# A change to a kernel

A Trainium2 kernel in Tile. Each change is traced through the code before it is run; then its result is given, and at the end why.

## The inputs

From the reference program:

~~~python
kernel_name = 'mk_seq_preln_d1_jaxref_r8_a25073'
_drawn_inputs = setup_inputs
def setup_inputs(seed: int=0):
    np.random.seed(seed)
    _w = jnp.asarray
    def _L0_attn_setup():
        import jax, jax.numpy as jnp
        import numpy as np
        N_HEADS = 16
        N_KV_HEADS = 4
        HEAD_DIM = 128
        D_MODEL = 256
        SINK = 4
        WINDOW = 32
        B, T = (2, 256)
        def _sink_window_mask(t: int) -> jnp.ndarray:
            pos = jnp.arange(t)
            q = pos[:, None]
            k = pos[None, :]
            return (k <= q) & ((k < SINK) | (k >= q - WINDOW + 1))
        def _masked_softmax(scores: jnp.ndarray, mask: jnp.ndarray) -> jnp.ndarray:
            floor = jnp.finfo(scores.dtype).min
            ms = jnp.where(mask, scores, floor)
            row_max = jnp.max(ms, axis=-1, keepdims=True)
            row_max = jnp.where(jnp.isfinite(row_max), row_max, jnp.zeros_like(row_max))
            ex = jnp.exp(ms - row_max) * mask.astype(scores.dtype)
            denom = jnp.maximum(jnp.sum(ex, axis=-1, keepdims=True), 1e-09)
            return ex / denom
        key = jax.random.key(seed)
        k0, k1, k2, k3, k4 = jax.random.split(key, 5)
        s = 1.0 / np.sqrt(D_MODEL)
        return {'x': jax.random.normal(k0, (B, T, D_MODEL), dtype=jnp.float32), 'wq': jax.random.normal(k1, (N_HEADS * HEAD_DIM, D_MODEL), dtype=jnp.float32) * s, 'wk': jax.random.normal(k2, (N_KV_HEADS * HEAD_DIM, D_MODEL), dtype=jnp.float32) * s, 'wv': jax.random.normal(k3, (N_KV_HEADS * HEAD_DIM, D_MODEL), dtype=jnp.float32) * s, 'wo': jax.random.normal(k4, (D_MODEL, N_HEADS * HEAD_DIM), dtype=jnp.float32) * s}
    _L0_attn_in = _L0_attn_setup()
    def _L0_ffn_setup():
        import jax, jax.numpy as jnp
        import numpy as np
        QMAX = 127.0
        QMIN = -128.0
        key = jax.random.key(seed)
        k1, k2, k3 = jax.random.split(key, 3)
        B, N, D, O = (4, 512, 256, 256)
        x = jax.random.normal(k1, (B, N, D), dtype=jnp.float32)
        weight = jax.random.normal(k2, (O, D), dtype=jnp.float32)
        bias = jax.random.normal(k3, (O,), dtype=jnp.float32)
        return {'x': x, 'weight': weight, 'bias': bias}
    _L0_ffn_in = _L0_ffn_setup()
    _d = {'L0_attn_x': _L0_attn_in['x'], 'L0_attn_wq': _L0_attn_in['wq'], 'L0_attn_wk': _L0_attn_in['wk'], 'L0_attn_wv': _L0_attn_in['wv'], 'L0_attn_wo': _L0_attn_in['wo'], 'L0_ffn_weight': _L0_ffn_in['weight'], 'L0_ffn_bias': _L0_ffn_in['bias']}
    _x0 = _d['L0_attn_x']
    _d['L0_attn_x'] = jax.random.normal(jax.random.fold_in(jax.random.key(seed), 1), (16, 256, 256), dtype=_x0.dtype)
    del _x0
    return _d
def setup_inputs(seed=0):
    import zlib
    import numpy as np
    out = dict(_drawn_inputs(seed))
    spreads = {}
    factors = {}
    for name, (base, spread) in spreads.items():
        noise = np.random.default_rng([zlib.crc32(name.encode()), seed]).standard_normal(out[name].shape)
        drawn = base * np.exp(spread * noise) if base else spread * noise
        out[name] = jnp.asarray(drawn.astype(out[name].dtype))
    for name, factor in factors.items():
        out[name] = (out[name] * factor).astype(out[name].dtype)
    return out
~~~

## The kernel

This version passes the check below.

~~~python
import math
from contextlib import ExitStack
import concourse.bass as bass
import concourse.tile as tile
from concourse import mybir
from concourse._compat import with_exitstack
from concourse.masks import make_identity
FP = mybir.dt.float32
BF = mybir.dt.bfloat16
AF = mybir.ActivationFunctionType
ALU = mybir.AluOpType
AX = mybir.AxisListType
NEG = -3.0e38
MAGIC = 12582912.0
LN_EPS = 1e-5
def in_written_order(tc):
    last = {}
    for ins in tc.nc.cur_bb.bb.instructions:
        if ins.engine in last:
            tc.add_manual_dep(
                ins, last[ins.engine].name,
                mybir.DependencyInfo(mybir.DependencyClass.NoSync, mybir.DependencyReason.DATA),
                reason="written order",
            )
        last[ins.engine] = ins
@with_exitstack
def kernel_body(
    ctx: ExitStack,
    tc: tile.TileContext,
    x: bass.AP,
    wqT: bass.AP,
    wkT: bass.AP,
    wvT: bass.AP,
    woT: bass.AP,
    wf: bass.AP,
    bias: bass.AP,
    out: bass.AP,
):
    nc = tc.nc
    pe, dve, act, pool, sp = nc.tensor, nc.vector, nc.scalar, nc.gpsimd, nc.sync
    B, T, DM = x.shape
    P = 128
    D = 128
    H = wqT.shape[1] // D
    G = wkT.shape[1] // D
    HG = H // G
    NC = DM // P
    NT = T // P
    SINK, WIN = 4, 32
    assert T == 2 * P and DM == 2 * P and HG == 4
    QB = 32
    NBLK = P // QB
    SB = T // QB
    NK = SINK + 2 * QB
    assert WIN == QB and HG * QB == P
    SCALE = 1.0 / math.sqrt(D)
    const = ctx.enter_context(tc.tile_pool(name="const", bufs=1))
    xp = ctx.enter_context(tc.tile_pool(name="xp", bufs=4))
    p1 = ctx.enter_context(tc.tile_pool(name="p1", bufs=1))
    p2 = ctx.enter_context(tc.tile_pool(name="p2", bufs=2))
    p3 = ctx.enter_context(tc.tile_pool(name="p3", bufs=3))
    ps_s = ctx.enter_context(tc.tile_pool(name="ps_s", bufs=1, space=bass.MemoryType.PSUM))
    ps_t = ctx.enter_context(tc.tile_pool(name="ps_t", bufs=1, space=bass.MemoryType.PSUM))
    ps_y = ctx.enter_context(tc.tile_pool(name="ps_y", bufs=1, space=bass.MemoryType.PSUM))
    ps_q = ctx.enter_context(tc.tile_pool(name="ps_q", bufs=1, space=bass.MemoryType.PSUM))
    ps_m = ctx.enter_context(tc.tile_pool(name="ps_m", bufs=2, space=bass.MemoryType.PSUM))
    x_v = x.rearrange("n (t p) d -> n p t d", p=P)
    out_v = out.rearrange("n (t p) d -> n p t d", p=P)
    xts = {}
    def load_x(n):
        if n < B:
            xts[n] = xp.tile([P, NT, DM], FP, tag="x", name=f"x_{n}")
            sp.dma_start(xts[n], x_v[n])
    xts[0] = xp.tile([P, NT, DM], FP, tag="x", name="x_0")
    for t in range(NT):
        sp.dma_start(xts[0][:, t], x_v[0, :, t])
    wv_sb = const.tile([P, NC, G * D], FP, name="wv_sb")
    sp.dma_start(wv_sb, wvT.rearrange("(c p) n -> p c n", p=P))
    wk_sb = const.tile([P, NC, G * D], FP, name="wk_sb")
    sp.dma_start(wk_sb, wkT.rearrange("(c p) n -> p c n", p=P))
    wq_sb = const.tile([P, NC, H * D], FP, name="wq_sb")
    wqT_v = wqT.rearrange("(c p) n -> p c n", p=P)
    for g in range(G):
        sl = slice(g * HG * D, (g + 1) * HG * D)
        sp.dma_start(wq_sb[:, :, sl], wqT_v[:, :, sl])
    load_x(1)
    wo_sb = const.tile([P, H, DM], FP, name="wo_sb")
    wf_sb = p1.tile([P, NC, DM], FP, name="wf_sb")
    bias_bc = const.tile([P, DM], FP, name="bias_bc")
    def other_loads():
        woT_v = woT.rearrange("(h p) n -> p h n", p=P)
        for g in range(G):
            sp.dma_start(wo_sb[:, g * HG : (g + 1) * HG, :], woT_v[:, g * HG : (g + 1) * HG, :])
        sp.dma_start(wf_sb, wf.rearrange("(c p) d -> p c d", p=P))
        sp.dma_start(bias_bc, bias.partition_broadcast(P))
    ident = const.tile([P, P], FP, name="ident")
    make_identity(nc, ident)
    ident16 = const.tile([P, P], BF, name="ident16")
    ones = const.tile([P, P], FP, name="ones")
    masks = const.tile([P, NT, NBLK, NK], FP, name="masks")
    half = const.tile([P, NT], FP, name="half")
    pool.memset(half, -0.5)
    root = const.tile([P, 1], FP, name="root")
    pool.memset(root, 0.5)
    floor = const.tile([P, NBLK], FP, name="floor")
    pool.memset(floor, 1e-9)
    magic = const.tile([P, 1], FP, name="magic")
    pool.memset(magic, MAGIC)
    def keep(ap, base, cm, step):
        pool.affine_select(
            out=ap, in_=ap, compare_op=ALU.is_ge, fill=NEG, base=base,
            pattern=[[step, ap.shape[1]]], channel_multiplier=cm,
        )
    def mask_steps():
        def build(b):
            pool.memset(masks[:, 0, b, :], 0.0)
            if b < 2:
                pool.memset(masks[:, 0, b, 0:SINK], NEG)
            if b == 0:
                pool.memset(masks[:, 0, b, SINK : SINK + QB], NEG)
            for h in range(HG):
                m = masks[h * QB : (h + 1) * QB, 0, b, :]
                keep(m[:, SINK:], QB, 1, -1)
                if b == 1:
                    keep(m[:, 2 * SINK :], SINK - 1, -1, 1)
                elif b == 2:
                    keep(m[:, SINK:], -1, -1, 1)
        def others():
            like = masks[:, 0, 2:3, :]
            pool.tensor_copy(masks[:, 0, 3:, :], like)
            pool.tensor_copy(masks[:, 1], like.to_broadcast([P, NBLK, NK]))
            pool.tensor_copy(ident16, ident)
            pool.memset(ones, 1.0)
        return [lambda b=b: build(b) for b in (2, 0, 1)] + [others]
    def statistics(src, tiles, tag, eng=pool):
        st = p2.tile([P, NT, nc.vector.BN_STATS_DIM], FP, tag="st", name=f"st_{tag}")
        mv = p3.tile([P, NT, nc.vector.BN_AGGR_DIM], FP, tag="mv", name=f"mv_{tag}")
        for j in tiles:
            dve.bn_stats(st[:, j, :], src[:, j, :])
        for j in tiles:
            dve.bn_aggr(mv[:, j, :], st[:, j, :])
        js = slice(tiles[0], tiles[-1] + 1)
        eng.tensor_scalar(mv[:, js, 1], mv[:, js, 1], LN_EPS, None, ALU.add)
        pool.tensor_tensor(mv[:, js, 1], mv[:, js, 1], half[:, js], ALU.pow)
        return mv
    def standardise(dst, src, mv, tiles):
        for j in tiles:
            dve.tensor_scalar(dst[:, j, :], src[:, j, :], mv[:, j, 0:1], mv[:, j, 1:2], ALU.subtract, ALU.mult)
    wqfT = const.tile([P, NC, DM], BF, name="wqfT")
    wsc_bc = const.tile([P, DM], FP, name="wsc_bc")
    def ffn_weight_steps():
        ws = p1.tile([P, NC], FP, name="ws")
        wq16 = p1.tile([P, NC, DM], BF, name="wq16")
        diag = p1.tile([P, NC, P], FP, name="diag")
        wr = p1.tile([P, NC], FP, name="wr")
        def scales():
            dve.tensor_reduce(ws, wf_sb, AX.X, ALU.max, apply_absolute_value=True)
            dve.tensor_scalar(ws, ws, 1e-8, 1.0 / 127.0, ALU.max, ALU.mult)
            dve.reciprocal(wr, ws)
        def quantise():
            for c in range(NC):
                dve.tensor_scalar(wf_sb[:, c, :], wf_sb[:, c, :], wr[:, c : c + 1], MAGIC, ALU.mult, ALU.add)
            pool.tensor_scalar(wf_sb, wf_sb, MAGIC + 127.0, MAGIC - 128.0, ALU.min, ALU.max)
        def diagonals():
            for c in range(NC):
                dve.tensor_scalar_mul(diag[:, c, :], ident, ws[:, c : c + 1])
        def narrow():
            dve.tensor_scalar_add(wq16, wf_sb, -MAGIC)
        def turn():
            for c in range(NC):
                pt = ps_m.tile([P, NC, P], BF, tag="m", name=f"wt_{c}")
                for o in range(NC):
                    pe.transpose(pt[:, o, :], wq16[:, o, c * P : (c + 1) * P], ident16)
                act.copy(wqfT[:, c, :], pt.rearrange("p o n -> p (o n)"))
        def spread_scales():
            pw = ps_m.tile([P, DM], FP, tag="m", name="pw")
            for c in range(NC):
                pe.matmul(pw[:, c * P : (c + 1) * P], ones, diag[:, c, :], start=True, stop=True)
            act.copy(wsc_bc, pw)
        return [scales, quantise, diagonals, narrow, turn, spread_scales]
    REGION = {2: (0, 0), 6: (0, 1), 1: (0, 2), 7: (0, 3), 4: (1, 0), 5: (1, 1), 3: (1, 2)}
    def y_banks(name):
        return [ps_y.tile([P, NBLK, P], FP, tag=f"y{k}", name=f"{name}_{k}") for k in range(2)]
    def region(p, i):
        return p[REGION[i][0]][:, REGION[i][1]]
    def fast_queries(n, h=0):
        return n > 0 and (n, h) != (B - 1, H - 2)
    def fast_output(n):
        return 0 < n < B - 1
    def left_sums(s, a11, a12, a21, a22):
        pool.tensor_add(s[0], a21, a22)
        pool.tensor_sub(s[1], s[0], a11)
        pool.tensor_sub(s[2], a11, a21)
        pool.tensor_sub(s[3], a12, s[1])
    def right_sums(t, b11, b12, b21, b22):
        pool.tensor_sub(t[0], b12, b11)
        pool.tensor_sub(t[1], b22, t[0])
        pool.tensor_sub(t[2], b22, b12)
        pool.tensor_sub(t[3], b21, t[1])
    def products(p, factors, order=(1, 2, 6, 7, 4, 5, 3)):
        a, sa, b, sb = factors
        pairs = {
            1: (a[0][0], b[0][0]), 2: (a[0][1], b[1][0]), 6: (sa[1], sb[1]), 7: (sa[2], sb[2]),
            4: (a[1][1], sb[3]), 5: (sa[0], sb[0]), 3: (sa[3], b[1][1]),
        }
        for i in order:
            yield region(p, i), *pairs[i]
    SMALL_FIRST = (4, 5, 3, 1, 2, 6, 7)
    turn_of = [0]
    def q_bank(other, name):
        return ps_q.tile([P, NBLK, P], FP, tag=f"q{turn_of[0] ^ other}", name=name)
    def banks_of_chunk(name):
        p = [ps_m.tile([P, NBLK, P], FP, tag="m", name=f"{name}_0"), q_bank(0, f"{name}_1")]
        turn_of[0] ^= 1
        return p
    def combine(eng, p, p1, c11_u, v, c12, c21_c22):
        u = c11_u[:, 1]
        def like(x, to):
            return x if to.ndim == x.ndim else x.rearrange("p ... (k i) -> p ... k i", i=to.shape[-1])
        def two(x, to):
            return like(x.unsqueeze(1).to_broadcast([P, 2, D]), to)
        eng.tensor_add(c11_u, like(p[0][:, 0:2], c11_u), two(p1, c11_u))
        eng.tensor_add(v, like(region(p, 7), v), u)
        eng.tensor_add(c21_c22, like(p[1][:, 0:2], c21_c22), v.unsqueeze(1).to_broadcast(c21_c22.shape))
        eng.tensor_add(c12, like(region(p, 5), c12), u)
        eng.tensor_add(c12, like(region(p, 3), c12), c12)
    class Products:
        def __init__(self, p, tag, to):
            self.p, self.tag, self.to, self.p1 = p, tag, to, None
        def first(self):
            self.p1 = p3.tile([P, D], FP, tag="p1", name=f"p1_{self.tag}")
            act.copy(self.p1, region(self.p, 1))
        def both_banks(self):
            copies = [p2.tile([P, 4 - j, P], FP, tag=f"b{j}", name=f"b{j}_{self.tag}") for j in range(2)]
            for k in (1, 0):
                act.copy(copies[k], self.p[k][:, 0 : 4 - k])
            self.p = copies
            self.p1 = region(self.p, 1)
        def combine(self, eng):
            combine(eng, self.p, self.p1, *self.to)
    xns, xnT, qt, kt, vw, xn_sums, mvs = {}, {}, {}, {}, {}, {}, {}
    wq_sums = const.tile([P, G, 4, 2, D], FP, name="wq_sums")
    keys_late = {}
    wk_sums = const.tile([P, 4, 2, D], FP, name="wk_sums")
    wv_sums = const.tile([P, 4, 2, D], FP, name="wv_sums")
    def weight_sums(w, sums):
        w = w.rearrange("p c (j e d) -> p c j e d", j=2, e=2)
        left_sums([sums[:, i] for i in range(4)], *(w[:, c, :, e] for e in range(2) for c in range(NC)))
    def factors(n, w, sums, pair):
        a = [[w[:, c, (2 * pair + e) * D : (2 * pair + e + 1) * D] for c in range(NC)] for e in range(2)]
        return (
            a, [sums[:, i, pair % 2] for i in range(4)],
            xn_blocks(n), [xn_sums[n][:, i] for i in range(4)],
        )
    def xn_blocks(n):
        return [[xnT[n][:, c, j * P : (j + 1) * P] for j in range(NT)] for c in range(NC)]
    def norm_steps(n):
        def stats():
            mvs[n] = statistics(xts[n], range(NT), f"a{n}")
        def norm():
            xns[n] = p1.tile([P, NT, DM], FP, tag="xn", name=f"xn_{n}")
            standardise(xns[n], xts[n], mvs.pop(n), range(NT))
        return [stats, norm]
    def turned(n):
        xnT[n] = p2.tile([P, NC, T], FP, tag="xnT", name=f"xnT_{n}")
        pt = ps_m.tile([P, NC, T], FP, tag="m", name=f"xt_{n}")
        for c in range(NC):
            for j in range(NT):
                pe.transpose(pt[:, c, j * P : (j + 1) * P], xns[n][:, j, c * P : (c + 1) * P], ident)
        dve.tensor_copy(xnT[n], pt)
        if fast_queries(n):
            xn_sums[n] = p2.tile([P, 4, P], FP, tag="xs4", name=f"xs4_{n}")
            b = xn_blocks(n)
            right_sums([xn_sums[n][:, i] for i in range(4)], *b[0], *b[1])
    def first_sequence():
        n = 0
        mv = [statistics(xts[n], [j], f"a{n}_{j}", dve) for j in range(NT)]
        xns[n] = p1.tile([P, NT, DM], FP, tag="xn", name=f"xn_{n}")
        xnT[n] = p2.tile([P, NC, T], FP, tag="xnT", name=f"xnT_{n}")
        for j in range(NT):
            standardise(xns[n], xts[n], mv[j], [j])
        for j in range(NT):
            pt = ps_m.tile([P, NC, P], FP, tag="m", name=f"xt_{n}_{j}")
            for c in range(NC):
                pe.transpose(pt[:, c], xns[n][:, j, c * P : (c + 1) * P], ident)
            (act.copy, dve.tensor_copy)[j](xnT[n][:, :, j * P : (j + 1) * P], pt)
    def keys_to(n, g, kb):
        k = p2.tile([P, 2, SB, NK], FP, tag="kt", name=f"kt_{n}_{g}")
        for e in range(2):
            kt[n, g + e] = k[:, e]
        dve.tensor_copy(k[:, :, :, SINK + QB :], kb)
        dve.tensor_copy(k[:, :, 1:, SINK : SINK + QB], kb[:, :, 0 : SB - 1, :])
        act.copy(k[:, :, 0, SINK : SINK + QB], kb[:, :, 0, :])
        act.copy(k[:, :, :, 0:SINK], kb[:, :, 0, 0:SINK].unsqueeze(2).to_broadcast([P, 2, SB, SINK]))
    def values_to(w, v, tiles):
        if 0 in tiles:
            sp.dma_start(w[0:SINK], v[0:SINK, 0].unsqueeze(1).to_broadcast([SINK, SB, 2 * D]))
            sp.dma_start(w[SINK : SINK + QB, 0, :], v[0:QB, 0])
            sp.dma_start(w[SINK : SINK + QB, NBLK, :], v[P - QB : P, 0])
        for t in tiles:
            sp.dma_start(w[SINK + QB : NK, t * NBLK, :], v[0:QB, t])
            for k in range(1, NBLK):
                sp.dma_start(w[SINK:NK, t * NBLK + k, :], v[(k - 1) * QB : (k + 1) * QB, t])
    def plain_keys(n, g):
        pk = ps_m.tile([P, 2, T], FP, tag="m", name=f"pk_{n}_{g}")
        for e in range(2):
            for c in range(NC):
                pe.matmul(
                    pk[:, e, :], wk_sb[:, c, (g + e) * D : (g + e + 1) * D], xnT[n][:, c, :],
                    start=(c == 0), stop=(c == NC - 1),
                )
        return lambda: keys_to(n, g, pk.rearrange("p e (k i) -> p e k i", i=QB))
    def plain_values(n, t):
        pv = ps_m.tile([P, G * D], FP, tag="m", name=f"pv_{n}_{t}")
        for c in range(NC):
            pe.matmul(
                pv, xnT[n][:, c, t * P : (t + 1) * P], wv_sb[:, c, :],
                start=(c == 0), stop=(c == NC - 1),
            )
        def rest():
            v = p2.tile([P, 3, 2, D], FP, tag="vt", name=f"vt_{n}_{t}")
            act.copy(v[:, 0:2].rearrange("p j e d -> p (j e d)"), pv)
            for p in range(2):
                if t == 0:
                    vw[n, p] = p3.tile([NK, SB, 2 * D], FP, tag="vw", name=f"vw_{n}_{p}")
                plain_values_to(vw[n, p], v[:, p].rearrange("p e d -> p (e d)"), t)
        return rest
    def plain_values_to(w, v, t):
        if t == 0:
            sp.dma_start(w[0:SINK], v[0:SINK].unsqueeze(1).to_broadcast([SINK, SB, 2 * D]))
            sp.dma_start(w[SINK : SINK + QB, 0, :], v[0:QB])
            sp.dma_start(w[SINK : SINK + QB, NBLK, :], v[P - QB : P])
        sp.dma_start(w[SINK + QB : NK, t * NBLK, :], v[0:QB])
        for k in range(1, NBLK):
            sp.dma_start(w[SINK:NK, t * NBLK + k, :], v[(k - 1) * QB : (k + 1) * QB])
    def keys(n, pair):
        p = banks_of_chunk(f"pk_{n}_{pair}")
        for to, left, right in products(p, factors(n, wk_sb, wk_sums, pair), SMALL_FIRST):
            pe.matmul(to, left, right, start=True, stop=True)
        k = p1.tile([P, 2, 3, D], FP, tag="ktmp", name=f"ktmp_{n}_{pair}")
        kb = k[:, :, 0:2].rearrange("p e j (k i) -> p e (j k) i", i=QB)
        rest = lambda: keys_to(n, 2 * pair, kb)
        keys_late[rest] = 1 + pair
        return Products(p, f"k_{n}_{pair}", (k[:, 0, 0:3:2], k[:, 1, 2], k[:, 0, 1], k[:, 1, 0:2])), rest
    def values(n, pair):
        p = banks_of_chunk(f"pv_{n}_{pair}")
        for to, left, right in products(p, factors(n, wv_sb, wv_sums, pair), SMALL_FIRST):
            pe.matmul(to, right, left, start=True, stop=True)
        v = p2.tile([P, 3, 2, D], FP, tag="vt", name=f"vt_{n}_{pair}")
        w = vw[n, pair] = p3.tile([NK, SB, 2 * D], FP, tag="vw", name=f"vw_{n}_{pair}")
        return Products(p, f"v_{n}_{pair}", (v[:, 0:3:2, 0], v[:, 2, 1], v[:, 1, 0], v[:, 0:2, 1])), (
            lambda: values_to(w, v.rearrange("p j e d -> p j (e d)"), range(NT))
        )
    def queries(n, h):
        g, hh = divmod(h, HG)
        if hh == 0:
            qt[n, g] = p2.tile([P, NT + 1, NBLK, HG, QB], FP, tag="qt", name=f"qt_{n}_{g}")
        q = qt[n, g]
        if fast_queries(n, h):
            p = [q_bank(k, f"pq_{n}_{h}_{k}") for k in range(2)]
            for to, left, right in products(p, factors(n, wq_sb, wq_sums[:, g], h // 2)):
                pe.matmul(to, left, right, start=True, stop=True)
            return Products(
                p, f"q_{n}_{h}", (q[:, 0:3:2, :, hh], q[:, 2, :, hh + 1], q[:, 1, :, hh], q[:, 0:2, :, hh + 1])
            )
        if hh == 0:
            pq = q_bank(0, f"pq_{n}_{h}")
            pq = pq.rearrange("p (e j) i -> p e (j i)", e=2)
        else:
            pq = ps_m.tile([P, 2, T], FP, tag="m", name=f"pq_{n}_{h}")
        for e in range(2):
            for c in range(NC):
                pe.matmul(
                    pq[:, e], wq_sb[:, c, (h + e) * D : (h + e + 1) * D], xnT[n][:, c, :],
                    start=(c == 0), stop=(c == NC - 1),
                )
        to = q[:, 0:NT, :, hh : hh + 2, :].rearrange("p t k h i -> p h (t k) i")
        return lambda: act.copy(to, pq.rearrange("p h (k i) -> p h k i", i=QB))
    ss, ads, oTs, pys, o_sums = {}, {}, {}, {}, {}
    wo_sums = const.tile([P, 4, H // 2, D], FP, name="wo_sums")
    def scores_and_turned(u, w):
        if u:
            n, g, t = u
            pss = ps_s.tile([P, NBLK, NK], FP, tag="s", name=f"pss_{n}_{g}_{t}")
        if w:
            sw = ss.pop(w)
            ptd = ps_t.tile([NK, NBLK * P], FP, tag="t", name=f"ptd_{w[0]}_{w[1]}_{w[2]}")
        for k in range(NBLK):
            if u:
                pe.matmul(
                    pss[:, k, :], qt[n, g][:, t, k].rearrange("p h i -> p (h i)"),
                    kt[n, g][:, t * NBLK + k, :], start=True, stop=True,
                )
            if w:
                pe.transpose(ptd[:, k * P : (k + 1) * P], sw[:, k, :], ident)
        if w:
            ad = ads[w] = p2.tile([NK, NBLK * P], FP, tag="ad", name=f"ad_{w[0]}_{w[1]}_{w[2]}")
            act.copy(ad, ptd)
        if u:
            s = ss[u] = p3.tile([P, NBLK, NK], FP, tag="sc", name=f"s_{n}_{g}_{t}")
            dve.scalar_tensor_tensor(s, pss, SCALE, masks[:, t], ALU.mult, ALU.add)
            nmax = p3.tile([P, NBLK], FP, tag="nmax", name=f"nmax_{n}_{g}_{t}")
            dve.tensor_reduce(nmax, s, AX.X, ALU.max, negate=True)
        return nmax if u else None
    def exponentials(n, g, t, nmax):
        s = ss[n, g, t]
        sm = p3.tile([P, NBLK], FP, tag="sm", name=f"sm_{n}_{g}_{t}")
        for k in range(NBLK):
            act.activation(
                s[:, k, :], s[:, k, :], AF.Exp, bias=nmax[:, k : k + 1], scale=1.0,
                accum_out=sm[:, k : k + 1],
            )
        return sm
    def normalised(n, g, t, sm):
        dve.tensor_tensor(sm, sm, floor, ALU.max)
        dve.reciprocal(sm, sm)
        s = ss[n, g, t]
        dve.tensor_mul(s, s, sm.unsqueeze(2).to_broadcast([P, NBLK, NK]))
    def times_values(n, g, t):
        ad = ads.pop((n, g, t))
        po = ps_m.tile([P, NBLK, HG, QB], FP, tag="m", name=f"po_{n}_{g}_{t}")
        for k in range(NBLK):
            pe.matmul(
                po[:, k].rearrange("p h i -> p (h i)"), vw[n, g // 2][:, t * NBLK + k, g % 2 * D : (g % 2 + 1) * D],
                ad[:, k * P : (k + 1) * P], start=True, stop=True,
            )
        def rest():
            if t == 0:
                oTs[n, g] = p2.tile([P, NT, HG, P], FP, tag="oT", name=f"oT_{n}_{g}")
            o = oTs[n, g]
            step = HG // 2 if (n, g, t) == units[-1] else HG
            for h in range(0, HG, step):
                hs = slice(h, h + step)
                act.copy(o[:, t, hs].rearrange("p h (k i) -> p k h i", i=QB), po[:, :, hs])
            if t == 1 and fast_output(n):
                s = o_sums[n, g] = p2.tile([P, 4, 2, P], FP, tag="os", name=f"os_{n}_{g}")
                left_sums([s[:, i] for i in range(4)], *(o[:, j, p : p + 2] for j in range(NT) for p in (0, 2)))
        return rest
    def wo_half(g, p, half):
        h = g * HG + 2 * p
        return wo_sb[:, h : h + 2, half * D : (half + 1) * D]
    def output_weight_sums(g):
        t = [wo_sums[:, i, 2 * g : 2 * g + 2] for i in range(4)]
        right_sums(t, *(wo_half(g, p, half) for p in range(2) for half in range(2)))
    def projected(n, g, t, heads=range(HG)):
        if (g, t, heads[0]) == (0, 0, 0):
            pys[n] = y_banks(f"py_{n}")
        py, o = pys[n][t][:, 0:2].rearrange("p i d -> p (i d)"), oTs[n, g]
        last = n == B - 1
        if last and g == heads[0] == 0:
            pe.matmul(py, ident, xts[n][:, t, :], start=True, stop=False)
        for hh in heads:
            h = g * HG + hh
            pe.matmul(py, o[:, t, hh, :], wo_sb[:, h, :], start=(h == 0 and not last), stop=(h == H - 1))
        if g == G - 1 and not last:
            return lambda: dve.tensor_add(xts[n][:, t, :], xts[n][:, t, :], py)
    def projected_fast(n, g, part):
        if (g, part) == (0, 0):
            pys[n] = y_banks(f"py_{n}")
        py, o, s = pys[n], oTs[n, g], o_sums[n, g]
        t = [wo_sums[:, i, 2 * g : 2 * g + 2] for i in range(4)]
        for i, left, right in (
            ((1, o[:, 0, 0:2], wo_half(g, 0, 0)), (2, o[:, 0, 2:4], wo_half(g, 1, 0)), (4, o[:, 1, 2:4], t[3])),
            ((6, s[:, 1], t[1]), (7, s[:, 2], t[2]), (5, s[:, 0], t[0]), (3, s[:, 3], wo_half(g, 1, 1))),
        )[part]:
            for e in range(2):
                pe.matmul(
                    region(py, i), left[:, e], right[:, e],
                    start=(g == 0 and e == 0 and i in (1, 4)), stop=(g == G - 1 and e == 1 and i in (7, 3)),
                )
        if (g, part) == (G - 1, 1):
            f = p1.tile([P, 6, D], FP, tag="pc", name=f"pc_{n}")
            sums = Products(py, f"y_{n}", (f[:, 0:5:4], f[:, 5], f[:, 1], f[:, 2:4]))
            def rest():
                sums.first()
                sums.combine(dve)
                xt = xts[n].rearrange("p t (i d) -> p (t i) d", d=D)
                pool.tensor_add(xt, xt, f[:, 0:4])
            return rest
    def ffn_steps(n):
        xt = xts[n]
        tiles, tag = range(NT), f"{n}"
        h = p1.tile([P, NT, DM], FP, tag="h", name=f"h_{tag}")
        h16 = p1.tile([P, NT, DM], BF, tag="h16", name=f"h16_{tag}")
        xs = p2.tile([P, NT], FP, tag="xs", name=f"xs_{tag}")
        hT = p1.tile([P, NT, NC, P], BF, tag="hT", name=f"hT_{tag}")
        y = p1.tile([P, NT, DM], FP, tag="yo", name=f"y_{tag}")
        got = []
        def stats():
            got.append(statistics(xt, tiles, f"f{tag}"))
        def norm():
            standardise(h, xt, got[0], tiles)
            dve.tensor_reduce(xs, h, AX.X, ALU.max, apply_absolute_value=True)
            dve.tensor_scalar(xs, xs, 1.0 / 127.0, 1e-12, ALU.mult, ALU.max)
            pool.tensor_add(xt, xt, bias_bc.unsqueeze(1).to_broadcast([P, NT, DM]))
        def quantise():
            xr = p2.tile([P, NT], FP, tag="xr", name=f"xr_{tag}")
            dve.reciprocal(xr, xs)
            for j in tiles:
                dve.scalar_tensor_tensor(
                    h[:, j, :], h[:, j, :], xr[:, j : j + 1], magic.to_broadcast([P, DM]), ALU.mult, ALU.add
                )
            pool.tensor_scalar(h, h, MAGIC + 127.0, MAGIC - 128.0, ALU.min, ALU.max)
            pool.tensor_scalar(h16, h, MAGIC, None, ALU.subtract)
        def turn():
            sp.dma_start_transpose(
                hT.rearrange("p j c t -> p (j c) t"), h16.rearrange("p j d -> p (j d)")
            )
        def linear():
            pa = ps_m.tile([P, NT, DM], FP, tag="m", name=f"pa_{tag}")
            for j in tiles:
                for c in range(NC):
                    pe.matmul(
                        pa[:, j, :], hT[:, j, c], wqfT[:, c, :],
                        start=(c == 0), stop=(c == NC - 1),
                    )
            for j in tiles:
                dve.scalar_tensor_tensor(y[:, j, :], pa[:, j, :], xs[:, j : j + 1], wsc_bc, ALU.mult, ALU.mult)
            pool.tensor_add(y, y, xt)
            sp.dma_start(out_v[n], y)
        return [stats, norm, quantise, turn, linear]
    def last_steps(j):
        n, tag = B - 1, f"last_{j}"
        py = pys[n][j][:, 0:2].rearrange("p i d -> p (i d)")
        d = p1.tile([P, 2, 3, D], FP, tag="ktmp", name=f"d_{tag}")[:, 0, 0:2].rearrange("p i d -> p (i d)")
        x2 = p1.tile([P, 6, D], FP, tag="pc", name=f"x2_{tag}")[:, 0:2].rearrange("p i d -> p (i d)")
        y = p1.tile([P, NT, DM], FP, tag="xn", name=f"y_{tag}")[:, 0]
        mv = p2.tile([P, nc.vector.BN_AGGR_DIM], FP, tag="mv2", name=f"mv_{tag}")
        top, by, xs, least = (p2.tile([P, 1], FP, tag=k, name=f"{k}_{tag}") for k in ("top", "by", "xs1", "least"))
        hT = p1.tile([P, NT, NC, P], BF, tag="hT", name=f"hT_{tag}")[:, 0]
        def stats():
            st = p2.tile([P, nc.vector.BN_STATS_DIM], FP, tag="st2", name=f"st_{tag}")
            dve.bn_stats(st, py)
            dve.bn_aggr(mv, st)
            pool.tensor_scalar(least, mv[:, 1:2], LN_EPS, 1e-24, ALU.add, ALU.mult)
            pool.tensor_tensor(least, least, root, ALU.pow)
            pool.tensor_scalar(mv[:, 1:2], mv[:, 1:2], LN_EPS, None, ALU.add)
            pool.tensor_tensor(mv[:, 1:2], mv[:, 1:2], half[:, 0:1], ALU.pow)
            dve.tensor_scalar(d, py, mv[:, 0:1], None, ALU.subtract)
            dve.tensor_reduce(top, d, AX.X, ALU.max, apply_absolute_value=True)
            act.copy(x2, py)
        def quantise():
            dve.tensor_scalar(top, top, 1.0 / 127.0, least, ALU.mult, ALU.max)
            dve.reciprocal(by, top)
            pool.tensor_mul(xs, top, mv[:, 1:2])
            pool.tensor_add(x2, x2, bias_bc)
            for c in range(NC):
                k = d[:, c * P : (c + 1) * P]
                dve.tensor_scalar(k, k, by, MAGIC, ALU.mult, ALU.add)
                dve.tensor_scalar(k, k, MAGIC + 127.0, MAGIC - 128.0, ALU.min, ALU.max)
        def turn():
            for c in range(NC):
                pt = (ps_s, ps_t)[c].tile([P, P], FP, tag="st"[c], name=f"ht_{tag}_{c}")
                pe.transpose(pt, d[:, c * P : (c + 1) * P], ident)
                dve.tensor_scalar(hT[:, c], pt, MAGIC, None, ALU.subtract)
        def linear():
            pa = ps_m.tile([P, DM], FP, tag="m", name=f"pa_{tag}")
            for c in range(NC):
                pe.matmul(pa, hT[:, c], wqfT[:, c, :], start=(c == 0), stop=(c == NC - 1))
            dve.scalar_tensor_tensor(y, pa, xs, wsc_bc, ALU.mult, ALU.mult)
            dve.tensor_add(y, y, x2)
            sp.dma_start(out_v[n, :, j], y)
        return [stats, quantise, turn, linear]
    units = [(n, g, t) for n in range(B) for g in range(G) for t in range(NT)]
    units[-3], units[-2] = units[-2], units[-3]
    PER = G * NT
    LAST = ((3, 3), (4, 5), (5, 5), (6, 6), (6, 7), (7, 7), (8, 8), (9, 9))
    chunks, early, asked, shares, small = {}, {}, {}, {}, {}
    def at(slot, f, what=small):
        what.setdefault(slot, []).append(f)
    for n in range(B):
        q = (-3, -2, -1, 0, 1, 2, 3, 4)
        if n == 0:
            q = (-1, -1, 0, 0, 1, 1, 2, 4)
            for slot, f in (
                (-1, lambda: plain_values(0, 0)), (-1, lambda: plain_keys(0, 0)),
                (0, lambda: plain_values(0, 1)), (2, lambda: plain_keys(0, 2)),
            ):
                at(slot, f, early)
        else:
            for slot, f, pair in ((-5, values, 0), (-3, keys, 0), (-1, keys, 1), (1, values, 1)):
                at(n * PER + slot, lambda f=f, n=n, pair=pair: f(n, pair), chunks)
        for slot, h in zip(q, range(0, H, 2)):
            at(n * PER + slot, (n, h), asked)
    for n in range(1, B):
        first = n * PER - 9
        for slot, f in zip((first, first + 1), (0, 1)):
            at(max(slot, f), lambda n=n, f=f: norm_steps(n)[f]())
        at(max(first + 2, 2), lambda n=n: turned(n))
        at(max(first - 5, 0), lambda n=n: n > 1 and load_x(n))
    for i, (n, g, t) in enumerate(units):
        if n == 0:
            at(i + 3, lambda u=(n, g, t): projected(*u), shares)
        elif n == B - 1:
            for slot, heads in zip(LAST[i % PER], ((0, 1), (2, 3))):
                at(slot + i - i % PER, lambda u=(n, g, t, heads): projected(*u), shares)
        elif t == 1:
            for part in range(2):
                at(i + 2 + part, lambda u=(n, g, part): projected_fast(*u), shares)
    at(0, lambda: weight_sums(wv_sb, wv_sums))
    at(1, lambda: weight_sums(wk_sb, wk_sums))
    for g in range(G):
        at((2, 3, 4, 6)[g], lambda g=g: weight_sums(wq_sb[:, :, g * HG * D : (g + 1) * HG * D], wq_sums[:, g]))
        at(7 + g, lambda g=g: output_weight_sums(g))
    at(0, other_loads)
    for slot, f in zip((3, 4, 7, 8, 10, 11), ffn_weight_steps()):
        at(slot, f)
    steps = {}
    for n in range(B - 1):
        done = (n + 1) * PER + 2
        for k, slot in enumerate((1, 2, 3, 4, 5)):
            def step(n=n, k=k):
                if k == 0:
                    steps[n] = ffn_steps(n)
                steps[n][k]()
            at(done + slot, step)
    warm = ps_m.tile([P, P], FP, tag="m", name="warm")
    for _ in range(17):
        pe.transpose(warm, ident, ident)
    junk = const.tile([P, NT], FP, name="junk")
    act.copy(junk, half)
    first_sequence()
    for f in mask_steps():
        f()
    for f in early.pop(-1):
        f()()
    for u in asked.pop(-1):
        queries(*u)()
    for f in early[0]:
        f()()
    def get(i):
        return units[i] if 0 <= i < len(units) else None
    waiting, later = None, {}
    for i in range(len(units) + 2):
        u, w = get(i), get(i - 1)
        chunk = chunks.pop(i, [None])[0]
        nmax = scores_and_turned(u, w)
        if waiting:
            waiting.first()
        shared = shares.pop(i, [])
        combined = []
        for k, f in enumerate(shared):
            combined.append(f())
            if i > len(units) and k == 0:
                tail[3]()
        if u:
            sm = exponentials(*u, nmax)
        if waiting:
            waiting.combine(dve)
        waiting = None
        rests = [f() for f in early.pop(i, []) if i]
        if not shared or i >= (B - 1) * PER:
            rests += [queries(n, h) for n, h in asked.get(i, []) if not fast_queries(n, h)]
            asked[i] = [u for u in asked.get(i, []) if fast_queries(*u)]
        values_out = times_values(*w) if w else None
        if chunk:
            chunk, chunk_rest = chunk()
            chunk.both_banks()
        for f in rests:
            f()
        if u:
            normalised(*u, sm)
        if w:
            values_out()
        for f in later.pop(i, []):
            f()
        for n, h in asked.pop(i, []):
            f = queries(n, h)
            if fast_queries(n, h):
                waiting = f
            else:
                f()
        if chunk:
            chunk.combine(pool)
            if chunk_rest in keys_late:
                at(i + keys_late[chunk_rest], chunk_rest, later)
            else:
                chunk_rest()
        for f in combined:
            if f:
                f()
        if i == len(units) - 1:
            tail = last_steps(0)
            for f in tail[:2]:
                f()
        for f in small.pop(i, []):
            f()
        if i == len(units):
            tail[2]()
    for f in last_steps(1):
        f()
    in_written_order(tc)
def kernel(
    L0_attn_x, L0_attn_wq, L0_attn_wk, L0_attn_wv, L0_attn_wo, L0_ffn_weight, L0_ffn_bias
):
    import numpy as np
    import concourse.bacc as bacc
    from concourse.bass_utils import run_bass_kernel_spmd
    ins = {
        "x": L0_attn_x,
        "wqT": np.asarray(L0_attn_wq).T,
        "wkT": np.asarray(L0_attn_wk).T,
        "wvT": np.asarray(L0_attn_wv).T,
        "woT": np.asarray(L0_attn_wo).T,
        "wf": L0_ffn_weight,
        "bias": L0_ffn_bias,
    }
    nc = bacc.Bacc("TRN2", target_bir_lowering=False, num_devices=1)
    arrays, args = {}, []
    for name, a in ins.items():
        a = np.ascontiguousarray(a)
        arrays[f"in_{name}_dram"] = a
        args.append(
            nc.dram_tensor(f"in_{name}_dram", a.shape, mybir.dt.from_np(a.dtype), kind="ExternalInput").ap()
        )
    args.append(nc.dram_tensor("out_dram", L0_attn_x.shape, FP, kind="ExternalOutput").ap())
    with tile.TileContext(nc) as tc:
        kernel_body(tc, *args)
    r = run_bass_kernel_spmd(nc, [arrays], core_ids=[0])
    return r.results[0]["out_dram"]
~~~

## The check

Each version is built for the chip and then run in the instruction-level simulator with its race detector on. The run must end, and the outputs must be finite and agree with the reference within bounds. A version can fail by a data race, a semaphore race, a deadlock, NaN or inf, wrong values, a read of memory that it has not written, or a refusal by the build. The simulator fills memory that was never written with NaN and refuses most reads of bytes that still belong to an earlier tile. Tile gives a tile its slot at its first write; tiles of one tag take their slots in the order in which the code first writes them, while other ready work may be reordered; a deadlock over slots is found when the kernel is built.

## Change 1, to the kernel above

~~~diff
--- before.py
+++ after.py
@@ -55,7 +55,7 @@
     assert WIN == QB and HG * QB == P
     SCALE = 1.0 / math.sqrt(D)
     const = ctx.enter_context(tc.tile_pool(name="const", bufs=1))
-    xp = ctx.enter_context(tc.tile_pool(name="xp", bufs=4))
+    xp = ctx.enter_context(tc.tile_pool(name="xp", bufs=2))
     p1 = ctx.enter_context(tc.tile_pool(name="p1", bufs=1))
     p2 = ctx.enter_context(tc.tile_pool(name="p2", bufs=2))
     p3 = ctx.enter_context(tc.tile_pool(name="p3", bufs=3))
@@ -614,6 +614,15 @@
                     steps[n] = ffn_steps(n)
                 steps[n][k]()
             at(done + slot, step)
+    pl = [const.tile([P, 2, NBLK, P], mybir.dt.uint16, name=f"pl_{k}") for k in range(1)]
+    dve.memset(pl[0], 0)
+    sx = const.tile([P, NBLK, NK], FP, name="sx")
+    dve.memset(sx, 1.5)
+    act.copy(pl[0][:, :, :, 0:NK].rearrange("p h b k -> p b k h"), sx.bitcast(mybir.dt.uint16).rearrange("p b (k h) -> p b k h", h=2))
+    zz = const.tile([P, 2, NBLK, P], mybir.dt.uint16, name="zz")
+    [sp.dma_start(zz[:, a].rearrange("(r h) b k -> r h (b k)", h=2), pl[0][a*64:(a+1)*64].rearrange("r h b k -> r h (b k)")) for a in range(2)]
+    adx = const.tile([P, 2, NBLK, 64], FP, name="adx")
+    sp.dma_start_transpose(adx.bitcast(mybir.dt.uint16).rearrange("p a b c -> p (a b) c"), zz.rearrange("p a b c -> p (a b c)"))
     warm = ps_m.tile([P, P], FP, tag="m", name="warm")
     for _ in range(17):
         pe.transpose(warm, ident, ident)
~~~

### Trace

1. The hunks, in order.
   - `xp` goes from `bufs=4` to `bufs=2`. It holds only tag `x`, [128, 2, 256] fp32, 2048 B per slot.
   - Before `warm`, four `const` tiles are added: `pl_0` and `zz` (uint16 [128,2,4,128]), `sx` (fp32 [128,4,68]) and `adx` (fp32 [128,2,4,64]). Two DVE memsets, one ScalarE copy, two SP DMAs and one SP DMA transpose are added with them. No PSUM tag changes.

2. Space, in bytes per partition.
   - The new tiles take 2048 + 1088 + 2048 + 2048 = 7232, and `xp` gives back 4096.
   - Old `const` is 88608 with small tiles rounded to 32: 16384 each for wq_sb, wo_sb, wq_sums and wo_sums; 4096 each for wv_sb, wk_sb, wk_sums and wv_sums; 6688 for the rest. With the new tiles it is 95840.
   - `xp` is 4096.
   - `p1` is 18496 (wf_sb, wq16, diag, ws, wr 4160; xn 2048; ktmp 3072; pc 3072; h 2048; h16 1024; hT 1024; yo 2048).
   - `p2` is 2 × 31808 = 63616, led by qt 6144, kt 4352, oT and os 4096 each, and vt 3072.
   - `p3` is 3 × 9888 = 29664, led by vw 8192 and sc 1088.
   - The sum is 211712. The Trainium skill's SBUF page leaves about 208 KiB. It fits by about 1,100, so no refusal for space follows.

3. Do the added operands hold bytes before they are read? `dve.memset(pl[0], 0)` covers all of `pl_0`. `sx` bitcast to uint16 is [128,4,136], split as k=68, h=2, and the destination view is p b k h = 128,4,68,2, so the shapes match. ScalarE copying small uint16 values in SBUF is harmless to the outputs.

4. The DMA into `zz` uses `zz[:, a].rearrange("(r h) b k -> r h (b k)", h=2)`. Here r steps two partitions and h one, on a non-leading dim. The Trainium skill's DMA page warns that such an SBUF pattern builds and runs but mis-addresses on silicon, since only dim 0 supplies partitions. Taken flat, a=0 and a=1 fill all 128 partitions of both halves of `zz`. The printed lines do not show which reading the simulator takes, so this stays a possible fault, met only in a run.

5. The transpose reads `zz` as [128, 1024] uint16 and writes `adx` as [128, 8, 128]. The dtype is 2-byte, it issues from SP and the destination is SBUF, which is the form `turn` uses on `hT`. Both transposing users sit on SP, so there is one stream. Nothing reads `adx`, so values are unaffected.

6. Now `bufs=2`. How long does each x tile live?
   - `load_x(n)` is placed at `max(first - 5, 0)` with `first = n*PER - 9`, so slot 8n−14. For n=2 that is slot 2; for n=8, slot 50; for n=15, slot 106.
   - For n < 15, the last reads of x_n lie in `ffn_steps(n)`: `done = 8(n+1)+2`, and `linear` at done+5 issues `pool.tensor_add(y, y, xt)`. For n=0 the slots are 11 to 15.
   - x_0 and x_1 take the two slots before the loop. x_2 is first written by `sp.dma_start(xts[n], x_v[n])` at i=2, and needs x_0's slot, free only after i=15.

7. Is that only a delay? The reads of x_2 come early: `norm_steps(2)[0]` is at slot 16−9 = 7, where `dve.bn_stats(st[:, j, :], src[:, j, :])` reads x_2. The reads of x_0 that must precede the release include DVE work at slots 11 and 12, `statistics(xt, tiles, ...)` and `standardise(h, xt, ...)`. `in_written_order(tc)` chains every instruction to its predecessor on the same engine, so these cannot move ahead of the slot 7 `bn_stats`.

8. The cycle therefore closes: the x_2 DMA waits for x_0's release; the release waits for `bn_stats` and `standardise` on x_0 at i=11 and 12; those stand behind `bn_stats` on x_2 at i=7 on DVE; that waits for the x_2 DMA.
   Could x_2 take x_1's slot instead? x_1 is read until slot 23, so that is later still.

9. SP gives a second cycle. The x_2 load at i=2 precedes, in SP's written order, `sp.dma_start_transpose` of ffn 0 at i=14. `linear` at 15 needs its `hT`, and the release of x_0 needs `linear`. Was this open with four slots? There x_4, at slot 18, is the first to reuse x_0, after slot 15, so the old depth closes it.

10. Ranking. The x slot cycle is forced on every schedule, because both DVE and SP are held to written order, and it should be found while slots are assigned in the build. The doubtful `zz` pattern would matter only afterwards. The forecast is a deadlock over the two slots of tag `x`, first at x_2.

Verdict before the run: it deadlocks (chance of passing: 3 in 100).

### Result

The version deadlocked.

~~~text
DeadlockException: Deadlock detected!
Tile x_2_467 (needed by I-468, InstDMACopy from kernel.py::73) is waiting for a slot of tag 'x' of pool 'xp' (bufs=2); all of that tag's slots are held by x_0_85, x_1_97.
Tile pq_1_6_0_844 (needed by I-846, InstMatmult from kernel.py::362) is waiting for a slot of tag 'q1' of pool 'ps_q' (bufs=1); all of that tag's slots are held by pq_1_4_0_775.
If the tiles on a line above must be live at the same time, raise bufs= for their tag or give some of them another tag.
  line 726, in kernel: with tile.TileContext(nc) as tc:
~~~

## Trying a fix

Steps 6 to 9 found it: `x_2_467` waits while `x_0_85` and `x_1_97` hold tag `x`. Three slots still close the cycle at x_3, so a repair needs four. Step 2's total would become 215808, about 3,000 above the limit; two scratch tiles can share existing slots to make room.

~~~diff
--- before.py
+++ after.py
@@ -56,5 +56,5 @@
     SCALE = 1.0 / math.sqrt(D)
     const = ctx.enter_context(tc.tile_pool(name="const", bufs=1))
-    xp = ctx.enter_context(tc.tile_pool(name="xp", bufs=2))
+    xp = ctx.enter_context(tc.tile_pool(name="xp", bufs=4))
     p1 = ctx.enter_context(tc.tile_pool(name="p1", bufs=1))
     p2 = ctx.enter_context(tc.tile_pool(name="p2", bufs=2))
@@ -620,7 +620,7 @@
     dve.memset(sx, 1.5)
     act.copy(pl[0][:, :, :, 0:NK].rearrange("p h b k -> p b k h"), sx.bitcast(mybir.dt.uint16).rearrange("p b (k h) -> p b k h", h=2))
-    zz = const.tile([P, 2, NBLK, P], mybir.dt.uint16, name="zz")
+    zz = p1.tile([P, 2, NBLK, P], mybir.dt.uint16, tag="yo", name="zz")
     [sp.dma_start(zz[:, a].rearrange("(r h) b k -> r h (b k)", h=2), pl[0][a*64:(a+1)*64].rearrange("r h b k -> r h (b k)")) for a in range(2)]
-    adx = const.tile([P, 2, NBLK, 64], FP, name="adx")
+    adx = p1.tile([P, 2, NBLK, 64], FP, tag="h", name="adx")
     sp.dma_start_transpose(adx.bitcast(mybir.dt.uint16).rearrange("p a b c -> p (a b) c"), zz.rearrange("p a b c -> p (a b c)"))
     warm = ps_m.tile([P, P], FP, tag="m", name="warm")
~~~

With four slots, x_4 loads at slot 18, after x_0's last read at slot 15. `zz` and `adx` fit tags `yo` and `h` at 2048 bytes each and finish before ffn 0 writes those tags, so the total stays 211712, about 1,100 under the limit. The remaining doubt is step 4's pattern: if later dims stay inside a partition, half of `zz` is unwritten when the transpose reads it. Chance of passing: 80 in 100.

The patched version was refused by the build.

~~~text
ValueError: I-134: the build refuses the DMA traced at kernel.py:623. Dim 1 of its destination access pattern on zz_133, [[2048, 64], [1024, 2], [1, 512]] ([step, count] in elements), steps 1 partition, but only dim 0's step may select partitions of SB. Step partitions in dim 0 only: reorder the other side of the copy instead, or issue one DMA for each step of dim 1.
  line 728, in kernel: r = run_bass_kernel_spmd(nc, [arrays], core_ids=[0])
~~~

### A second try, on top of the first

The slot deadlock no longer shows; the build now reports the fault that step 4 left open and the first patch did not touch. In the destination on `zz_133`, [[2048, 64], [1024, 2], [1, 512]], one partition of `zz` is 2 × 4 × 128 = 1024 elements. Dim 0, r, therefore steps two partitions, and dim 1, h, steps one, which only dim 0 may do. The source slice of `pl_0` is legal: its h steps 512 elements inside a partition. A repair can write the same bytes with h fixed in each DMA. Four DMAs, one for each pair of a and h, do that: each sends 512 elements of partitions 64a + r of `pl_0` to partitions 2r + h of `zz`. The other printed `rearrange` calls on SBUF tiles split only free dimensions, so none repeats the slip.

~~~diff
--- before.py
+++ after.py
@@ -621,5 +621,5 @@
     act.copy(pl[0][:, :, :, 0:NK].rearrange("p h b k -> p b k h"), sx.bitcast(mybir.dt.uint16).rearrange("p b (k h) -> p b k h", h=2))
     zz = p1.tile([P, 2, NBLK, P], mybir.dt.uint16, tag="yo", name="zz")
-    [sp.dma_start(zz[:, a].rearrange("(r h) b k -> r h (b k)", h=2), pl[0][a*64:(a+1)*64].rearrange("r h b k -> r h (b k)")) for a in range(2)]
+    [sp.dma_start(zz[:, a].rearrange("(r h) b k -> r h (b k)", h=2)[:, h], pl[0][a*64:(a+1)*64, h].rearrange("r b k -> r (b k)")) for a in range(2) for h in range(2)]
     adx = p1.tile([P, 2, NBLK, 64], FP, tag="h", name="adx")
     sp.dma_start_transpose(adx.bitcast(mybir.dt.uint16).rearrange("p a b c -> p (a b) c"), zz.rearrange("p a b c -> p (a b c)"))
~~~

Each destination becomes [[2048, 64], [1, 512]], so only dim 0 selects partitions. The four writes are disjoint and cover 4 × 64 × 512 = 131072 elements, all of `zz`, before the transpose reads it. Nothing computed reads `adx`, and space stays at 211712 bytes. Two doubts remain: whether the build accepts a step of two partitions in dim 0, and whether another fault stands behind this refusal. Chance of passing: 88 in 100.

The patched version passed the check.

The run confirms four `x` slots with shared space and one DMA per a and h; no hunk was tested alone, and the patched version was not run on a chip. It cures both faults. "A repair needs four" holds for the printed load and `norm_steps` slots. Sharing slots for `pl_0` and `sx` (3136 B) instead would also fit. The patch takes back the cut of `xp` to two slots and gives up separate `const` space for `zz` and `adx`.

## Why change 1 failed

The deciding rule comes from `in_written_order`: with each engine held to written order, the last reads of a tile cannot move ahead of a load and its first reader that are written before them, while that load waits for those same reads to free its slot. Before the change, four slots put each reuse behind those reads.

The second fault has its own rule, from the Trainium skill's DMA page: on the SBUF side only dim 0 selects partitions. The change brought that pattern in; the printed SBUF copies before it keep partitions in dim 0.

On a chip. The build stops while the instructions are being ordered, so no program exists and nothing reaches a chip.

The trace in hindsight. Steps 6 to 8 decided it: the load at slot 2, the read at slot 7 and the release after 15 recount correctly. Step 9's SP cycle is also real in the code, though the message does not single it out. Step 2's total of 211712 recounts.

Step 4's doubt about `(r h)` on the partition dim of `zz` was sound, but its words "met only in a run" are false: once the slots sufficed, the build refused the DMA. The patched version reaches partitions through dim 0 alone.

To carry over. When a pool's `bufs` is cut in a kernel whose engines are pinned to written order, compare the slot of each prefetch, and of its first reader, with the last read of the tile whose place it must take. When the depth is restored, add up the bytes that the other new tiles have taken. In an SBUF-side DMA pattern, check that no dim after dim 0 steps partitions.
